# A change to a kernel

A Trainium2 kernel in raw Bass for eight cores. Each change is traced through the code before it is run; then its result is given, and at the end why.

## The inputs

From the reference program:

~~~python
kernel_name = 'mk_recurrent_d1_jaxref_r8_2e92ee'
~~~

The reference program's inputs, by name, type and shape, before any split over the cores:

~~~text
L0_attn_x: float32 [1, 1024, 512]
L0_attn_wq_a: float32 [192, 512]
L0_attn_q_norm_w: float32 [192]
L0_attn_wq_b: float32 [6144, 192]
L0_attn_wkv_a: float32 [128, 512]
L0_attn_kv_norm_w: float32 [64]
L0_attn_wkv_b: float32 [8192, 64]
L0_attn_wo: float32 [512, 4096]
L0_ffn_W_q: int32 [512, 512]
L0_ffn_scales: float32 [512, 32, 1]
L0_ffn_zeros: float32 [512, 32, 1]
L0_ffn_mask: int32 [512, 512]
L0_ffn_scale2: float32 [512, 1]
L0_ffn_bias: float32 [512]
~~~

## The kernel

This version passes the check below. Parts that the changes do not touch are left out, as marked.

~~~python
from contextlib import ExitStack
import numpy as np
import concourse.bass as bass
from concourse import mybir
ALU = mybir.AluOpType
ACT = mybir.ActivationFunctionType
AX = mybir.AxisListType
F32 = mybir.dt.float32
F32R = mybir.dt.float32r
F16 = mybir.dt.float16
I32 = mybir.dt.int32
NCORES = 8
P = 128
S, D = 1024, 512
NT, KT = S // P, D // P
NH, NOPE, ROPE, VD = 32, 128, 64, 128
QL, KL = 192, 64
QT = QL - P
HW = KL + ROPE
QROWS, KVROWS = NOPE + ROPE, NOPE + VD
NG, GS = 32, D // 32
LN_EPS, RMS_EPS = 1e-5, 1e-6
SCALE = float(np.float32(1.0) / np.sqrt(np.float32(QROWS)))
MASKED = -3.0e38
BANK = 512
RG = S // NT // NCORES
HPG = P // RG
NHG = NH // HPG
QUAD = 4
NQ = NH // QUAD
UNITS = NHG * NT
SHORTS, LONGS = [3, 0, 2, 1], [7, 4, 6, 5]
MIXED = [2, 4, 1, 7, 0, 6, 3, 5]
ATTEND = ([(hg, g) for hg in (0, 1) for g in SHORTS] + [(hg, g) for hg in (0, 1) for g in LONGS] +
          [(hg, g) for hg in (2, 3) for g in MIXED])
HEADS_OF = [hg for hg, _ in ATTEND]
GROUP = [g for _, g in ATTEND]
PAIR_HEADS = HEADS_OF[::2]
PAIRS_UNTIL = [max(k for k, of in enumerate(PAIR_HEADS) if of == hg) + 1 for hg in range(NHG)]
LONG = [g >= NT // 2 for g in GROUP]
CHUNKS_BEFORE = [sum(g // 4 + 1 for g in GROUP[:u]) for u in range(UNITS + 1)]
AHEAD = 3
def alike_before(u, back):
    alike = [v for v in range(u) if LONG[v] == LONG[u]]
    return alike[-back] if len(alike) >= back else None
PACK_MAIN, PACK_TAIL, PACK_K, PACK_PE = QUAD * P, QUAD * QT, QUAD * KL, 2 * QUAD * ROPE
PACK = PACK_MAIN + PACK_TAIL + PACK_K + PACK_PE
PAIR = 2
PACKS = 3
WO_OWN = 3
WO_RING = 10
O_RING = 4
Y_EARLY = (12, 13, 20)
LAST_Y = QUAD
EARLY_WORK = [("w", 0, 0), ("w", 1, 1), ("q", 0, 3), ("q", 1, 4), ("w", 2, 0), ("qt", 0, 1), ("qt", 1, 3), ("w", 3, 4),
              ("q", 2, 0), ("q", 3, 1)]
def schedule():
    before, after = [[] for _ in range(UNITS)], [[] for _ in range(UNITS)]
    slots = [
        (0, ("qt", 2, 0)), (0, ("qt", 3, 1)), (0, ("k", 4)), (1, ("w", 4, 0)), (1, ("k", 5)), (2, ("k", 6)), (3, ("q", 4, 1)),
        (3, ("k", 7)), (4, ("w", 5, 0)), (4, ("kt", 1)), (5, ("qt", 4, 1)), (6, ("q", 5, 0)), (7, ("w", 6, 1)), (8, ("qt", 5, 0)),
        (8, ("q", 6, 1)), (9, ("w", 7, 0)), (10, ("qt", 6, 1)), (10, ("q", 7, 0)), (11, ("qt", 7, 1)),
        (12, ("v", 0, 0)), (13, ("v", 1, 0)), (20, ("v", 2, 0)), (22, ("v", 3, 0)),
        (25, ("v", 4, 0)), (26, ("v", 5, 0)), (28, ("z", 0, 0)),
    ]
    for slot, item in slots:
        before[slot] += [item]
    y_slots = [14, 14, 16, 16, 17, 18, 18, 20, 22, 23, 23, 24, 24, 24, 24, 26, 26, 27, 28, 29, 30, 30, 31]
    for head, slot in enumerate(y_slots):
        (before if head in Y_EARLY else after)[slot] += [("y", head)]
    return before, after, y_slots
BEFORE, AFTER, Y_SLOTS = schedule()
def head_before(head):
    return head - WO_RING if head >= WO_RING else None
ROUND_HEADS, round_after = [[] for _ in range(UNITS + 1)], 0
for head in range(NH):
    before = head_before(head)
    free = 0 if before is None else Y_SLOTS[before] if before < len(Y_SLOTS) else UNITS
    round_after = max(round_after, min(UNITS, max(12 + head // 2, free + 1)))
    ROUND_HEADS[round_after].append(head)
GATE_FROM = 3
LAST_VALUES = [("v", NQ - 2, 0), ("v", NQ - 1, 2)]
BANKS = 5
BANK_USES = [[w for w in EARLY_WORK + [w for u in range(UNITS) for w in BEFORE[u] + AFTER[u] if len(w) == 3] + LAST_VALUES
              if w[2] == bank] for bank in range(BANKS)]
def f32(ap):
    return ap.bitcast(F32)
def swapped(ap):
    dims = " ".join("abc"[:len(ap.shape) - 2])
    return ap.rearrange(f"p {dims} (j e) -> p {dims} j e", e=2)[..., ::-1]
def build(nc, x, x_cols, x_own, wqa_t, wkv_a, own_tables, q_pack, wv_t, wo_t, w_int, w_mask, w_scale, w_zero,
          gate_rows, key_rope, own_mask, out):
    ctx = ExitStack()
    def sb(name, shape, dt=F32):
        return ctx.enter_context(nc.sbuf_tensor(name, shape, dt))
    def sem(name):
        return ctx.enter_context(nc.semaphore(name))
    ps_long = ctx.enter_context(nc.psum_tensor("ps_long", [P, 2 * BANK], F32))
    ps_short = ctx.enter_context(nc.psum_tensor("ps_short", [P, BANK], F32))
    ps_t = [ctx.enter_context(nc.psum_tensor(f"ps_t{i}", [P, BANK], F32)) for i in range(2)]
    ps_pv = ctx.enter_context(nc.psum_tensor("ps_pv", [P, BANK], F32))
    ps_gap = ctx.enter_context(nc.psum_tensor("ps_gap", [P, BANK], F32))
    ps_y = ctx.enter_context(nc.psum_tensor("ps_y", [P, BANK], F32))
    work_bank = [ps_gap, ps_y, ps_long[:, 0:BANK], ps_t[0], ps_t[1]]
    last_y = [w[:, 0:D // 2] for w in (ps_short, ps_long[:, BANK:2 * BANK])]
    ident = sb("ident", [P, P])
    causal = sb("causal", [P, S])
    rope_k = sb("rope_k", [P, 2, 2, NT // 2, ROPE])
    ln_eps, rms_eps = sb("ln_eps", [P, 1]), sb("rms_eps", [P, 1])
    rows_own = sb("rows_own", [P, 2 * ROPE + QL + KL])
    cos_q, sin_q = rows_own[:, 0:ROPE], rows_own[:, ROPE:2 * ROPE]
    qw_row, kvw_row = rows_own[:, 2 * ROPE:2 * ROPE + QL], rows_own[:, 2 * ROPE + QL:2 * ROPE + QL + KL]
    gate_pair = rope_k[:, :, :, :, :].rearrange("p h s t c -> p h (s t c)")
    scale2_row, bias_row = gate_pair[:, 0, :], gate_pair[:, 1, :]
    x_t = sb("x_t", [P, NT, D])
    w_gate = x_t[:, 0:KT, :]
    gate_mask = x_t[:, KT:2 * KT, :]
    w_gate_int, mask_int = w_gate.bitcast(I32), gate_mask.bitcast(I32)
    own = sb("own", [P, D])
    own_t = sb("own_t", [P, KT, P])
    gate = sb("gate", [P, D])
    k_hi, k_lo = sb("k_hi", [P, S], F32R), sb("k_lo", [P, S], F32R)
    v_parts = sb("v_parts", [P, NT, 2 * KL], F16)
    qn = sb("qn", [P, QL + QT])
    qn_hi, qn_lo = sb("qn_hi", [P, 2, P], F32R), sb("qn_lo", [P, 2, P], F32R)
    pack = [sb(f"pack{i}", [P, PACK]) for i in range(PACKS)]
    b_hi = [sb(f"b_hi{i}", [P, 2, QUAD, HW], F32R) for i in range(2)]
    b_lo = [sb(f"b_lo{i}", [P, QUAD, HW], F32R) for i in range(2)]
    q_row = [sb(f"q_row{i}", [P, QUAD, HW]) for i in range(2)]
    rot_a, rot_b = sb("rot_a", [P, QUAD, ROPE]), sb("rot_b", [P, QUAD, ROPE])
    turn_a, turn_b = sb("turn_a", [P, QUAD, ROPE]), sb("turn_b", [P, QUAD, ROPE])
    q_hi = [sb(f"q_hi{i}", [P, NT, HPG, RG], F32R) for i in range(NHG)]
    q_lo = [sb(f"q_lo{i}", [P, NT, HPG, RG], F32R) for i in range(NHG)]
    sm_long = [sb(f"sm_long{i}", [P, S]) for i in range(2)]
    sm_short = [sb(f"sm_short{i}", [P, BANK]) for i in range(2)]
    p_long = [sb(f"p_long{i}", [P, S]) for i in range(2)]
    p_short = [sb(f"p_short{i}", [P, BANK]) for i in range(2)]
    pt_hi_long = [sb(f"pt_hi_long{i}", [P, S], F16) for i in range(2)]
    pt_lo_long = [sb(f"pt_lo_long{i}", [P, S], F16) for i in range(2)]
    pt_hi_short = [sb(f"pt_hi_short{i}", [P, BANK], F16) for i in range(2)]
    pt_lo_short = [sb(f"pt_lo_short{i}", [P, BANK], F16) for i in range(2)]
    row_min, row_sum, row_rcp = sb("row_min", [P, UNITS]), sb("row_sum", [P, UNITS]), sb("row_rcp", [P, UNITS])
    o_row = [sb(f"o_row{i}", [P, 2 * KL]) for i in range(O_RING)]
    o_t = [sb(f"o_t{i}", [P, NT, HPG, RG]) for i in range(2)]
    wv = [sb(f"wv{i}", [P, HPG, VD]) for i in range(2)]
    oh_hi, oh_lo = sb("oh_hi", [P, HPG, P], F32R), sb("oh_lo", [P, HPG, P], F32R)
    wo_raw = [sb(f"wo_raw{i}", [P, QUAD, D]) for i in range(2)]
    wo_hi = [sb(f"wo_hi{i}", [P, D], F32R) for i in range(WO_OWN)]
    wo_lo = [sb(f"wo_lo{i}", [P, D], F32R) for i in range(WO_OWN)]
    wo_places = [(wo_hi[i][:, :], wo_lo[i][:, :]) for i in range(WO_OWN)]
    for w in b_hi:
        halves = w[:, :, :, :].rearrange("p s h c -> p s (h c)")
        wo_places += [(halves[:, 0, :], halves[:, 1, :])]
    wo_places += [tuple(w[:, :, :].rearrange("p h c -> p (h c)") for w in b_lo)]
    for hg in range(2):
        for w in (q_hi[hg], q_lo[hg]):
            flat = w[:, :, :, :].rearrange("p t h r -> p (t h r)")
            wo_places += [(flat[:, 0:D], flat[:, D:2 * D])]
    def wo_parts(head):
        return wo_places[head % WO_RING]
    gate_scale, gate_zero = wo_raw
    wqa = sm_long[0][:, 0:KT * QL].rearrange("p (k c) -> p k c", k=KT)
    k_rows = sm_long[1][:, :].rearrange("p (t c) -> p t c", t=NT)
    wkva = sm_short[0]
    wkva_c = gate[:, :].rearrange("p (k c) -> p k c", k=KT)
    x_rows = [w[:, i * HPG // 2:(i + 1) * HPG // 2, :].rearrange("p h c -> p (h c)") for w in wv for i in range(2)]
    x_rows += [wo_raw[0][:, i, :] for i in range(NT // 2)]
    own_n = p_short[0]
    result = p_short[0]
    squares, key_raw = [w[:, D:D + 4 * ROPE].rearrange("p (t c) -> p t c", t=4) for w in p_long]
    kv = [ps_long[:, j * BANK:(j + 1) * BANK].rearrange("p (t c) -> p t c", t=4) for j in range(2)]
    key_bank = [ps_short, ps_long[:, 0:BANK]]
    junk = sb("junk", [P, QL])
    wkva_stat, wkva_mv = sb("wkva_stat", [P, 6]), sb("wkva_mv", [P, 2])
    own_stat, own_mv = sb("own_stat", [P, 6]), sb("own_mv", [P, 2])
    own_rstd, own_rms = sb("own_rstd", [P, 1]), sb("own_rms", [P, 1])
    k_stat, k_mv = sb("k_stat", [P, NT, 6]), sb("k_mv", [P, NT, 2])
    k_scale, k_sq = sb("k_scale", [P, 2, NT]), sb("k_sq", [P, NT])
    act_warm = sb("act_warm", [P, 1])
    own_in, wqa_in, wkva_in, rows_in, mask_in = [sem(n) for n in ("own_in", "wqa_in", "wkva_in", "rows_in", "mask_in")]
    key_rope_in = [sem(f"key_rope_in{i}") for i in range(2)]
    x_in, x_t_in = [[sem(f"{name}{i}") for i in range(NT)] for name in ("x_in", "x_t_in")]
    pack_in = [sem(f"pack_in{i}") for i in range(PACKS)]
    wv_in = [sem(f"wv_in{i}") for i in range(2)]
    wo_in = [sem(f"wo_in{i}") for i in range(2)]
    gate_in, gate_rows_in = sem("gate_in"), sem("gate_rows_in")
    ident_ready, eps_ready, causal_ready = sem("ident_ready"), sem("eps_ready"), sem("causal_ready")
    own_step, own_std, own_n_ready, own_t_ready, own_t_taken = [sem(n) for n in (
        "own_step", "own_std", "own_n_ready", "own_t_ready", "own_t_taken")]
    qa_ready, qa_std, qa_step, qn_ready, qn_t_ready, qn_hi_ready, qn_done = [sem(n) for n in (
        "qa_ready", "qa_std", "qa_step", "qn_ready", "qn_t_ready", "qn_hi_ready", "qn_done")]
    wkva_step, wkva_t_ready, wkva_ready = sem("wkva_step"), sem("wkva_t_ready"), sem("wkva_ready")
    k_stats, k_mv_ready, squares_ready, k_sq_ready, k_sum_ready, k_scale_std, k_scale_ready = [sem(n) for n in (
        "k_stats", "k_mv_ready", "squares_ready", "k_sq_ready", "k_sum_ready", "k_scale_std", "k_scale_ready")]
    kv_ready = sem("kv_ready")
    key_raw_ready, key_rot, key_turned, key_lat_ready, k_rows_ready, k_t_ready, k_hi_ready, k_done = [sem(n) for n in (
        "key_raw_ready", "key_rot", "key_turned", "key_lat_ready", "k_rows_ready", "k_t_ready", "k_hi_ready", "k_done")]
    v_hi_ready, v_ready = sem("v_hi_ready"), sem("v_ready")
    qw_ready, qw_hi, qw_done, pe_hi, pe_lo = [sem(n) for n in ("qw_ready", "qw_hi", "qw_done", "pe_hi", "pe_lo")]
    qp_ready, qp_taken, q_rot, q_rows, qt_ready, qt_hi, qt_done = [sem(n) for n in (
        "qp_ready", "qp_taken", "q_rot", "q_rows", "qt_ready", "qt_hi", "qt_done")]
    scores_ready, masked_ready, probs_ready, rcp_ready = [sem(n) for n in ("scores_ready", "masked_ready", "probs_ready", "rcp_ready")]
    pt_ready, pt_hi, pt_done, pv_ready, o_taken = [sem(n) for n in ("pt_ready", "pt_hi", "pt_done", "pv_ready", "o_taken")]
    ot_ready, ot_taken, vp_ready, oh_hi_ready, oh_done = [sem(n) for n in ("ot_ready", "ot_taken", "vp_ready", "oh_hi_ready", "oh_done")]
    turn_ready, second_rows = sem("turn_ready"), sem("second_rows")
    wo_hi_ready, wo_done, y_ready = sem("wo_hi_ready"), sem("wo_done"), sem("y_ready")
    mask_ready, zero_taken, scaled, deq_done = sem("mask_ready"), sem("zero_taken"), sem("scaled"), sem("deq_done")
    z_ready, z_taken, z_biased, gate_ready = sem("z_ready"), sem("z_taken"), sem("z_biased"), sem("gate_ready")
    gated, own_added, result_ready, out_done = sem("gated"), sem("own_added"), sem("result_ready"), sem("out_done")
    def unit_buffers(u):
        b = sum(LONG[v] == LONG[u] for v in range(u)) % 2
        if LONG[u]:
            return ps_long, sm_long[b], p_long[b], pt_hi_long[b], pt_lo_long[b]
        return ps_short, sm_short[b], p_short[b], pt_hi_short[b], pt_lo_short[b]
    def by_group(k):
        return sorted((2 * k, 2 * k + 1), key=lambda u: GROUP[u])
    def by_row(i, tiles):
        return k_scale[:, i, tiles].unsqueeze(2).to_broadcast([P, 4, KL])
    def half_columns(half):
        return slice(half * D // 2, (half + 1) * D // 2)
    def score_start(g):
        return P if g == 4 else 0
    def wait_taken(eng, item):
        kind, j, _ = item
        if kind == "w":
            eng.wait_ge(qw_done, j + 1)
        elif kind == "q":
            eng.wait_ge(qp_taken, j + 1)
        elif kind == "qt":
            eng.wait_ge(qt_done, j + 1)
        elif kind == "v":
            eng.wait_ge(oh_done, j + 1)
        else:
            eng.wait_ge(z_taken, 1)
    def wait_bank_free(eng, item):
        uses = BANK_USES[item[2]]
        at = uses.index(item)
        if at > 0:
            wait_taken(eng, uses[at - 1])
        elif item[2] == 1:
            eng.wait_ge(wkva_ready, 1)
        elif item[2] == 2:
            eng.wait_ge(masked_ready, UNITS)
    def by_quad(table):
        return table.unsqueeze(1).to_broadcast([P, QUAD, ROPE])
    def pairs(w):
        return w.rearrange("p h (j e) -> p h j e", e=2)
    def wait_pack(eng, j):
        eng.wait_ge(pack_in[j % PACKS], 16 * (j // PACKS + 1))
    def wait_rope_lows(eng, j):
        eng.wait_ge(pe_lo, 2 * (j + 1))
    def wait_rows(eng, j):
        if j % 2:
            eng.wait_ge(second_rows, j // 2 + 1)
        else:
            eng.wait_ge(q_rows, j // 2 + 1)
    def pack_parts(j):
        w, tail, keys, rope = pack[j % PACKS], PACK_MAIN, PACK_MAIN + PACK_TAIL, PACK - PACK_PE
        return w[:, 0:tail], w[:, tail:keys], w[:, keys:rope], w[:, rope:PACK].rearrange("p (s h c) -> p s h c", s=2, h=QUAD)
    def tail_rows(w, odd):
        halves = [w[rows, 1, :, :].rearrange("p (q o) c -> p q o c", o=PAIR)[:, :, odd, :] for rows in (slice(0, QT), slice(QT, P))]
        return halves[::-1] if odd else halves
    def rope_tails(j):
        return pack_parts(j)[3][QT:P, 1], b_hi[j % 2][QT:P, 1, :, KL:HW]
    def tail_products(bank, odd):
        at = work_bank[bank][odd * QT:(odd + 1) * QT, QUAD * KL:2 * QUAD * KL]
        return at.rearrange("p (q o c) -> p q o c", q=QUAD // PAIR, o=PAIR)[:, :, odd, :]
    block = ctx.enter_context(nc.Block())
    @block.sync
    def _(sp):
        def load_pack(j):
            if j >= PACKS:
                sp.wait_ge(qw_ready, j - PACKS + 1)
                wait_rope_lows(sp, j - PACKS)
            sp.dma_start(pack[j % PACKS][:, :], q_pack[j]).then_inc(pack_in[j % PACKS], 16)
        def load_wv(hg):
            if hg < 2:
                sp.wait_ge(k_stats, NT // 2)
            else:
                sp.wait_ge(vp_ready, 2 * (hg - 1))
            sp.dma_start(wv[hg % 2][:, :, :], wv_t[hg]).then_inc(wv_in[hg % 2], 16)
        def load_wo(q):
            if q < 2:
                sp.wait_ge(deq_done, KT)
            else:
                sp.wait_ge(wo_done, QUAD * (q - 1))
            sp.dma_start(wo_raw[q % 2][:, :, :], wo_t[q]).then_inc(wo_in[q % 2], 16)
        def load_own():
            sp.dma_start(own[:, :], x_own).then_inc(own_in, 16)
        def load_key_weights():
            sp.dma_start(wkva[:, :], wkv_a).then_inc(wkva_in, 16)
        def load_query_weights():
            sp.dma_start(wqa, wqa_t).then_inc(wqa_in, 16)
        def load_own_tables():
            sp.dma_start(rows_own[:, :], own_tables).then_inc(rows_in, 16)
        def load_own_mask():
            sp.dma_start(causal[:, S - P:S], own_mask).then_inc(mask_in, 16)
        def load_key_rope(half):
            sp.dma_start(rope_k[:, half, :, :, :], key_rope[half]).then_inc(key_rope_in[half], 16)
        def load_x(i):
            sp.dma_start(x_rows[i], x[i * P:(i + 1) * P, :]).then_inc(x_in[i], 16)
        def load_x_t(i):
            sp.dma_start(x_t[:, i, :], x_cols[i]).then_inc(x_t_in[i], 16)
        load_own()
        load_key_weights()
        load_pack(0)
        load_x_t(0)
        load_query_weights()
        load_x_t(1)
        load_own_tables()
        load_pack(1)
        load_x_t(2)
        load_x_t(3)
        for i in range(4):
            load_x(i)
        load_key_rope(0)
        load_own_mask()
        load_pack(2)
        load_pack(3)
        for i in range(4, NT):
            load_x_t(i)
            load_x(i)
        load_key_rope(1)
        load_pack(4)
        load_pack(5)
        load_wv(0)
        load_pack(6)
        load_pack(7)
        sp.wait_ge(k_stats, NT)
        sp.dma_start(gate_scale[:, :, :], w_scale).then_inc(gate_in, 16)
        sp.dma_start(gate_zero[:, :, :], w_zero).then_inc(gate_in, 16)
        sp.wait_ge(kv_ready, NT)
        sp.dma_start(w_gate_int, w_int).then_inc(gate_in, 16)
        sp.dma_start(mask_int, w_mask).then_inc(gate_in, 16)
        sp.wait_ge(k_rows_ready, 4)
        sp.dma_start(gate_pair, gate_rows).then_inc(gate_rows_in, 16)
        load_wv(1)
        load_wo(0)
        load_wo(1)
        load_wo(2)
        load_wo(3)
        load_wv(2)
        load_wo(4)
        load_wo(5)
        load_wv(3)
        load_wo(6)
        load_wo(7)
        for half in range(2):
            cols = half_columns(half)
            sp.wait_ge(result_ready, half + 1)
            sp.dma_start(out[:, cols], result[:, cols]).then_inc(out_done, 16)
        sp.wait_ge(out_done, 32)
    @block.tensor
    def _(pe):
        def split_product(dst, a_hi, a_lo, w_hi, w_lo, first=True, last=True):
            pe.matmul(dst, a_hi, w_hi, start=first, stop=False)
            pe.matmul(dst, a_hi, w_lo, start=False, stop=False)
            return pe.matmul(dst, a_lo, w_hi, start=False, stop=last)
        def query_weights(j, bank):
            dst = work_bank[bank]
            main, tail, wk, _ = pack_parts(j)
            wait_pack(pe, j)
            for h in range(QUAD):
                keys = slice(h * KL, (h + 1) * KL)
                pe.matmul(dst[:, keys], main[:, h * P:(h + 1) * P], wk[:, keys], start=True, stop=True)
            for pair in range(QUAD // PAIR):
                both = slice(pair * PAIR * KL, (pair + 1) * PAIR * KL)
                mm = pe.matmul(dst[:, QUAD * KL + pair * P:QUAD * KL + (pair + 1) * P], tail[:, both], wk[:, both],
                               start=True, stop=True)
            mm.then_inc(qw_ready, 1)
        def queries(j, bank):
            pe.wait_ge(qw_done, j + 1)
            wait_rope_lows(pe, j)
            if j == 0:
                pe.wait_ge(qn_done, 1)
            dst = work_bank[bank][:, :]
            flat = lambda w: w.rearrange("p h c -> p (h c)")
            hi, lo, tail = flat(b_hi[j % 2][:, 0, :, :]), flat(b_lo[j % 2][:, :, :]), flat(b_hi[j % 2][:, 1, :, :])
            pe.matmul(dst, qn_hi[:, 0, :], hi, start=True, stop=False)
            pe.matmul(dst, qn_hi[:, 0, :], lo, start=False, stop=False)
            pe.matmul(dst, qn_lo[:, 0, :], hi, start=False, stop=False)
            pe.matmul(dst, qn_hi[:, 1, :], tail, start=False, stop=False)
            pe.matmul(dst, qn_lo[:, 1, :], tail, start=False, stop=True).then_inc(qp_ready, 1)
        def query_transposes(j, bank):
            wait_rows(pe, j)
            for h in range(QUAD):
                mm = pe.transpose(work_bank[bank][:, h * P:(h + 1) * P], q_row[j % 2][:, h, :], ident[:, :])
            mm.then_inc(qt_ready, 1)
        def value_products(j, bank):
            hg, half = j // 2, j % 2
            pe.wait_ge(ot_taken, PAIRS_UNTIL[hg])
            pe.wait_ge(wv_in[hg % 2], 16 * (hg // 2 + 1))
            for i in range(QUAD):
                h = half * QUAD + i
                mm = pe.matmul(work_bank[bank][:, i * P:(i + 1) * P], wv[hg % 2][:, h, :], o_t[hg % 2][:, :, h, :],
                               start=True, stop=True)
            mm.then_inc(vp_ready, 1)
        def gate_product(bank):
            pe.wait_ge(deq_done, KT)
            for k in range(KT):
                mm = pe.matmul(work_bank[bank][:, :], own_t[:, k, :], w_gate[:, k, :], start=k == 0, stop=k == KT - 1)
            mm.then_inc(z_ready, 1)
        def attended_transposes(k):
            pe.wait_ge(o_taken, 2 * k + 2)
            for i, u in enumerate(by_group(k)):
                mm = pe.transpose(ps_pv[:, i * P:(i + 1) * P], o_row[u % O_RING][:, :], ident[:, :])
            mm.then_inc(ot_ready, 1)
        def output_product(head, dst=None, cols=slice(0, D)):
            if head % QUAD == 0:
                pe.wait_ge(oh_done, head // QUAD + 1)
            if head % PAIR == 0:
                pe.wait_ge(wo_done, head + PAIR)
            if head == 0:
                wait_taken(pe, [w for w in BANK_USES[1]][-1])
            h, (w_hi, w_lo) = head % HPG, wo_parts(head)
            split_product(ps_y[:, :] if dst is None else dst, oh_hi[:, h, :], oh_lo[:, h, :], w_hi[:, cols], w_lo[:, cols],
                          first=head in (0, NH - LAST_Y), last=head in (NH - LAST_Y - 1, NH - 1)).then_inc(y_ready, 1)
        def work(item):
            if len(item) == 3:
                wait_bank_free(pe, item)
            if item[0] == "k":
                key_product(item[1])
            elif item[0] == "kt":
                key_transposes(item[1])
            elif item[0] == "w":
                query_weights(item[1], item[2])
            elif item[0] == "q":
                queries(item[1], item[2])
            elif item[0] == "qt":
                query_transposes(item[1], item[2])
            elif item[0] == "v":
                value_products(item[1], item[2])
            elif item[0] == "z":
                gate_product(item[2])
            else:
                output_product(item[1])
        def scores(u):
            hg, g = ATTEND[u]
            if u == HEADS_OF.index(hg):
                pe.wait_ge(qt_done, 2 * hg + 2)
            if u == 0:
                pe.wait_ge(k_done, 1)
            if u == LONG.index(True):
                pe.wait_ge(k_done, 2)
            if (v := alike_before(u, 1)) is not None:
                pe.wait_ge(masked_ready, v + 1)
            dst, width, start = unit_buffers(u)[0], (g + 1) * P, score_start(g)
            rows = lambda w: w[hg][:, g, :, :].rearrange("p h r -> p (h r)")
            for c in range(0, start + width, BANK):
                at, end = max(c, start), max(min(c + BANK, start + width), c + 2 * P)
                keys = slice(at - start, end - start)
                mm = split_product(dst[:, at:end], rows(q_hi), rows(q_lo), k_hi[:, keys], k_lo[:, keys])
            mm.then_inc(scores_ready, 1)
        def prob_transposes(u):
            g, probs = GROUP[u], unit_buffers(u)[2]
            pe.wait_ge(probs_ready, u + 1)
            for c in range(g // 4 + 1):
                k = CHUNKS_BEFORE[u] + c
                if k >= 2:
                    pe.wait_ge(pt_done, k - 1)
                else:
                    wait_taken(pe, BANK_USES[3 + k][-1])
                for b in range(4 * c, min(4 * c + 4, g + 1)):
                    mm = pe.transpose(ps_t[k % 2][:, (b % 4) * P:(b % 4 + 1) * P], probs[:, b * P:(b + 1) * P], ident[:, :])
                mm.then_inc(pt_ready, 1)
        def weighted_latents(u):
            g = GROUP[u]
            hi, lo = unit_buffers(u)[3:5]
            if u % 2:
                pe.wait_ge(o_taken, u)
            elif u >= 2:
                pe.wait_ge(ot_taken, u // 2)
            for b in range(g + 1):
                if b % 4 == 0:
                    pe.wait_ge(pt_done, CHUNKS_BEFORE[u] + b // 4 + 1)
                blk = slice(b * P, (b + 1) * P)
                pe.matmul(ps_pv[:, 0:2 * KL], hi[:, blk], v_parts[:, b, :], start=b == 0, stop=False)
                mm = pe.matmul(ps_pv[:, 0:KL], lo[:, blk], v_parts[:, b, 0:KL], start=False, stop=b == g)
            mm.then_inc(pv_ready, 1)
        def key_product(i):
            pe.wait_ge(x_t_in[i], 16)
            if i == 0:
                pe.wait_ge(wkva_ready, 1)
            for k in range(KT):
                mm = pe.matmul(kv[i // 4][:, i % 4, :], x_t[:, i, k * P:(k + 1) * P], wkva_c[:, k, :], start=k == 0, stop=k == KT - 1)
            mm.then_inc(kv_ready, 1)
        def key_transposes(half):
            pe.wait_ge(k_rows_ready, 2 * half + 2)
            for t in range(4):
                mm = pe.transpose(key_bank[half][:, t * P:(t + 1) * P], k_rows[:, 4 * half + t, :], ident[:, :])
            mm.then_inc(k_t_ready, 1)
        def query_latent_transposes():
            pe.wait_ge(qn_ready, 1)
            for part in range(2):
                mm = pe.transpose(ps_short[:, part * P:(part + 1) * P], qn[:, part * P:(part + 1) * P], ident[:, :])
            mm.then_inc(qn_t_ready, 1)
        def warm_up(products):
            pe.wait_ge(ident_ready, 2)
            for _ in range(products):
                pe.transpose(ps_t[0][:, 0:P], ident[:, :], ident[:, :])
        def own_transposes():
            pe.wait_ge(own_n_ready, 1)
            for k in range(KT):
                mm = pe.transpose(ps_short[:, k * P:(k + 1) * P], own_n[:, k * P:(k + 1) * P], ident[:, :])
            mm.then_inc(own_t_ready, 1)
        def key_weight_transposes():
            pe.wait_ge(wkva_step, 3)
            for k in range(KT):
                mm = pe.transpose(ps_y[:, k * P:(k + 1) * P], wkva[:, k * P:(k + 1) * P], ident[:, :])
            mm.then_inc(wkva_t_ready, 1)
        def own_products():
            pe.wait_ge(own_t_taken, 1)
            pe.wait_ge(wqa_in, 16)
            for k in range(KT):
                mm = pe.matmul(ps_pv[:, 0:QL], own_t[:, k, :], wqa[:, k, :], start=k == 0, stop=k == KT - 1)
            mm.then_inc(qa_ready, 1)
        warm_up(16)
        own_transposes()
        key_weight_transposes()
        work(EARLY_WORK[0])
        key_product(0)
        own_products()
        key_product(1)
        work(EARLY_WORK[1])
        key_product(2)
        query_latent_transposes()
        key_product(3)
        for item in EARLY_WORK[2:6]:
            work(item)
        key_transposes(0)
        work(EARLY_WORK[6])
        scores(0)
        work(EARLY_WORK[7])
        scores(1)
        work(EARLY_WORK[8])
        prob_transposes(0)
        scores(2)
# ... lines 538 to 568 left out
    def _(act):
# ... lines 570 to 591 left out
        def round_rope_weights(j):
            wait_pack(act, j)
            if j >= 2:
                act.wait_ge(qp_ready, j - 1)
            act.copy(b_hi[j % 2][:, :, :, KL:HW], pack_parts(j)[3]).then_inc(pe_hi, 1)
        def query_weights_taken(j, bank):
            hi = b_hi[j % 2]
            act.wait_ge(qw_ready, j + 1)
            act.copy(hi[:, 0, :, 0:KL], work_bank[bank][:, 0:QUAD * KL].rearrange("p (h c) -> p h c", h=QUAD))
            for odd in range(PAIR):
                op = act.copy(tail_rows(hi, odd)[0][:, :, 0:KL], tail_products(bank, odd))
            op.then_inc(qw_hi, 1)
        def attended_columns(k):
            act.wait_ge(ot_ready, k + 1)
            hg, (low, high) = PAIR_HEADS[k], [GROUP[u] for u in by_group(k)]
            if hg >= 2:
                act.wait_ge(vp_ready, 2 * (hg - 1))
            act.copy(o_t[hg % 2][:, low:high + 1:high - low, :, :].rearrange("p t h r -> p t (h r)"),
                     ps_pv[:, 0:2 * P].rearrange("p (t c) -> p t c", t=2)).then_inc(ot_taken, 1)
        def softmax_exp(u):
            _, masked, probs, _, _ = unit_buffers(u)
            width = (GROUP[u] + 1) * P
            act.wait_ge(masked_ready, u + 1)
            if (v := alike_before(u, 2)) is not None:
                act.wait_ge(pt_ready, CHUNKS_BEFORE[v + 1])
            act.activation(probs[:, 0:width], masked[:, 0:width], ACT.Exp, scale=-1.0, bias=row_min[:, u:u + 1],
                           accum_out=row_sum[:, u:u + 1]).then_inc(probs_ready, 1)
        def prob_parts(u):
            g, hi = GROUP[u], unit_buffers(u)[3]
            if (v := alike_before(u, 2)) is not None:
                act.wait_ge(pv_ready, v + 1)
            for c in range(g // 4 + 1):
                k = CHUNKS_BEFORE[u] + c
                width = min(BANK, (g + 1) * P - c * BANK)
                act.wait_ge(pt_ready, k + 1)
                act.copy(hi[:, c * BANK:c * BANK + width], ps_t[k % 2][:, 0:width]).then_inc(pt_hi, 1)
        def attended_rows(u):
            act.wait_ge(pv_ready, u + 1)
            act.wait_ge(rcp_ready, u + 1)
            if u >= O_RING:
                act.wait_ge(ot_ready, (u - O_RING) // 2 + 1)
            act.activation(o_row[u % O_RING][:, :], ps_pv[:, 0:2 * KL], ACT.Copy,
                           scale=row_rcp[:, u:u + 1]).then_inc(o_taken, 1)
        def mask_numbers(k):
            if k == 0:
                act.wait_ge(gate_in, 64)
            act.copy(gate_mask[:, k, :], mask_int[:, k, :]).then_inc(mask_ready, 1)
        act.wait_ge(eps_ready, 2)
        act.activation(act_warm[:, :], ln_eps[:, :], ACT.Sqrt)
        def own_deviations():
            act.wait_ge(own_step, 2)
            act.activation(own_rstd[:, :], own_mv[:, 1:2], ACT.Sqrt, bias=ln_eps[:, :]).then_inc(own_std, 1)
        def own_taken():
            act.wait_ge(own_t_ready, 1)
            act.copy(own_t[:, :, :], ps_short[:, :].rearrange("p (k t) -> p k t", k=KT)).then_inc(own_t_taken, 1)
        def key_weights_taken():
            act.wait_ge(wkva_t_ready, 1)
            act.copy(wkva_c, ps_y[:, :].rearrange("p (k c) -> p k c", k=KT)).then_inc(wkva_ready, 1)
        def query_norm_squares():
            act.wait_ge(qa_ready, 1)
            act.activation(junk[:, :], ps_pv[:, 0:QL], ACT.Square, accum_out=own_rms[:, :]).then_inc(qa_std, 1)
            act.wait_ge(qa_std, 1)
            act.activation(own_rms[:, :], own_rms[:, :], ACT.Sqrt, scale=1.0 / QL, bias=rms_eps[:, :]).then_inc(qa_std, 1)
        def query_latents_taken():
            act.wait_ge(qn_t_ready, 1)
            act.copy(qn_hi[:, :, :], ps_short[:, 0:2 * P].rearrange("p (s t) -> p s t", s=2)).then_inc(qn_hi_ready, 1)
        def key_squares(half):
            act.wait_ge(kv_ready, 4 * half + 4)
            if half:
                act.wait_ge(k_sq_ready, 1)
            act.activation(squares, kv[half][:, :, 0:KL], ACT.Square, scale=KL ** -0.5).then_inc(squares_ready, 1)
        def key_rope_columns(half):
            act.wait_ge(kv_ready, 4 * half + 4)
            if half:
                act.wait_ge(key_turned, 1)
            act.copy(key_raw, kv[half][:, :, KL:HW]).then_inc(key_raw_ready, 1)
        def key_scales(half):
            tiles = slice(4 * half, 4 * half + 4)
            act.wait_ge(k_sum_ready, 2 * half + 2)
            act.activation(k_scale[:, :, tiles], k_scale[:, :, tiles], ACT.Sqrt).then_inc(k_scale_std, 1)
        def keys_taken(half):
            act.wait_ge(k_t_ready, half + 1)
            act.copy(k_hi[:, half * BANK:(half + 1) * BANK], key_bank[half][:, :]).then_inc(k_hi_ready, 1)
# ... lines 675 to 699 left out
        for u in range(UNITS):
# ... lines 701 to 713 left out
            if u == 4:
                keys_taken(1)
            if GATE_FROM <= u < GATE_FROM + KT:
                mask_numbers(u - GATE_FROM)
        attended_columns(UNITS // 2 - 1)
        for item in LAST_VALUES:
# ... lines 720 to 723 left out
    def _(dve):
# ... lines 725 to 761 left out
        def row_reciprocal(u):
            dve.wait_ge(probs_ready, u + 1)
            dve.reciprocal(row_rcp[:, u:u + 1], row_sum[:, u:u + 1]).then_inc(rcp_ready, 1)
        def prob_rests(u):
            g = GROUP[u]
            hi, lo = unit_buffers(u)[3:5]
            for c in range(g // 4 + 1):
                k = CHUNKS_BEFORE[u] + c
                width = min(BANK, (g + 1) * P - c * BANK)
                cols = slice(c * BANK, c * BANK + width)
                dve.wait_ge(pt_hi, k + 1)
                dve.tensor_tensor(lo[:, cols], ps_t[k % 2][:, 0:width], hi[:, cols], ALU.subtract).then_inc(pt_done, 1)
        def query_weight_rests(j, bank):
            hi, lo = b_hi[j % 2], b_lo[j % 2]
            dve.wait_ge(qw_hi, j + 1)
            dve.tensor_tensor(lo[:, :, 0:KL], work_bank[bank][:, 0:QUAD * KL].rearrange("p (h c) -> p h c", h=QUAD),
                              f32(hi[:, 0, :, 0:KL]), ALU.subtract)
            for odd in range(PAIR):
                high, low = [w[:, :, 0:KL] for w in tail_rows(hi, odd)]
                op = dve.tensor_tensor(low, tail_products(bank, odd), f32(high), ALU.subtract)
            op.then_inc(qw_done, 1)
        def round_output_weights(head):
            q = head // QUAD
            dve.wait_ge(wo_in[q % 2], 16 * (q // 2 + 1))
            if (before := head_before(head)) is not None:
                dve.wait_ge(y_ready, before + 1)
            elif head >= WO_OWN + 3:
                dve.wait_ge(scores_ready, 2 * PAIRS_UNTIL[(head - WO_OWN - 3) // 2])
            elif head >= WO_OWN:
                dve.wait_ge(qp_ready, NQ)
            dve.tensor_copy(wo_parts(head)[0], wo_raw[q % 2][:, head % QUAD, :]).then_inc(wo_hi_ready, 1)
        def zero_off(k):
            dve.wait_ge(gate_in, 64)
            dve.tensor_tensor(w_gate[:, k, :], w_gate_int[:, k, :], gate_zero[:, k, :], ALU.subtract).then_inc(zero_taken, 1)
        def own_statistics():
            dve.wait_ge(own_in, 16)
            dve.bn_stats(own_stat[:, :], own[:, :]).then_inc(own_step, 1)
            dve.wait_ge(own_step, 1)
            dve.bn_aggr(own_mv[:, :], own_stat[:, :]).then_inc(own_step, 1)
        def own_rows_normalised():
            dve.wait_ge(own_std, 1)
            dve.reciprocal(own_rstd[:, :], own_rstd[:, :]).then_inc(own_step, 1)
            dve.wait_ge(own_step, 3)
            dve.tensor_scalar(own_n[:, :], own[:, :], own_mv[:, 0:1], own_rstd[:, :], ALU.subtract, ALU.mult).then_inc(own_n_ready, 1)
        def key_weight_statistics():
            dve.wait_ge(wkva_in, 16)
            dve.bn_stats(wkva_stat[:, :], wkva[:, :]).then_inc(wkva_step, 1)
            dve.wait_ge(wkva_step, 1)
            dve.bn_aggr(wkva_mv[:, :], wkva_stat[:, :]).then_inc(wkva_step, 1)
        def key_weights_centred():
            dve.wait_ge(wkva_step, 2)
            dve.tensor_scalar(wkva[:, :], wkva[:, :], wkva_mv[:, 0:1], None, ALU.subtract).then_inc(wkva_step, 1)
        def query_rows(j):
            rope = q_row[j % 2][:, :, KL:HW]
            dve.wait_ge(qp_taken, j + 1)
            dve.wait_ge(rows_in, 16)
            dve.tensor_tensor(turn_a[:, :, :], rope, by_quad(cos_q), ALU.mult).then_inc(turn_ready, 1)
            dve.tensor_tensor(pairs(turn_b[:, :, :]), swapped(rope), pairs(by_quad(sin_q)), ALU.mult).then_inc(turn_ready, 1)
            dve.wait_ge(turn_ready, 2 * (j // 2 + 1))
            dve.tensor_tensor(rope, turn_a[:, :, :], turn_b[:, :, :], ALU.add).then_inc(second_rows, 1)
        def key_statistics(i):
            dve.wait_ge(x_in[i], 16)
            dve.bn_stats(k_stat[:, i, :], x_rows[i]).then_inc(k_stats, 1)
        def key_variances(half):
            for i in range(4 * half, 4 * half + 4):
                dve.wait_ge(k_stats, i + 1)
                dve.bn_aggr(k_mv[:, i, :], k_stat[:, i, :]).then_inc(k_mv_ready, 1)
        def key_sums(half):
            tiles = slice(4 * half, 4 * half + 4)
            dve.wait_ge(squares_ready, half + 1)
            dve.tensor_reduce(k_sq[:, tiles], squares, AX.X, ALU.add).then_inc(k_sq_ready, 1)
        def key_norms(half):
            tiles = slice(4 * half, 4 * half + 4)
            dve.wait_ge(k_mv_ready, 4 * half + 4)
            dve.tensor_scalar(k_scale[:, 0, tiles], k_mv[:, tiles, 1], LN_EPS, None, ALU.add).then_inc(k_sum_ready, 1)
            dve.wait_ge(k_sum_ready, 2 * half + 1)
            dve.wait_ge(k_sq_ready, half + 1)
            dve.scalar_tensor_tensor(out=k_scale[:, 1, tiles], in0=k_scale[:, 0, tiles], scalar=RMS_EPS, in1=k_sq[:, tiles],
                                     op0=ALU.mult, op1=ALU.add).then_inc(k_sum_ready, 1)
        def query_latents():
            dve.wait_ge(qa_std, 2)
            dve.reciprocal(own_rms[:, :], own_rms[:, :]).then_inc(qa_step, 1)
            dve.wait_ge(qa_step, 1)
            dve.wait_ge(rows_in, 16)
            dve.scalar_tensor_tensor(out=qn[:, 0:QL], in0=ps_pv[:, 0:QL], scalar=own_rms[:, :], in1=qw_row,
                                     op0=ALU.mult, op1=ALU.mult).then_inc(qa_step, 1)
            dve.wait_ge(qa_step, 2)
            dve.tensor_copy(qn[:, QL:QL + QT], qn[:, P:QL]).then_inc(qn_ready, 1)
        def query_latent_rests():
            dve.wait_ge(qn_hi_ready, 1)
            dve.tensor_tensor(qn_lo[:, :, :], ps_short[:, 0:2 * P].rearrange("p (s t) -> p s t", s=2), f32(qn_hi[:, :, :]),
                              ALU.subtract).then_inc(qn_done, 1)
        def key_reciprocals(half):
            tiles = slice(4 * half, 4 * half + 4)
            dve.wait_ge(k_scale_std, half + 1)
            dve.reciprocal(k_scale[:, :, tiles], k_scale[:, :, tiles]).then_inc(k_scale_ready, 1)
        def key_latents(half):
            tiles = slice(4 * half, 4 * half + 4)
            dve.wait_ge(k_scale_ready, half + 1)
            dve.tensor_tensor(k_rows[:, tiles, 0:KL], kv[half][:, :, 0:KL], by_row(1, tiles), ALU.mult).then_inc(key_lat_ready, 1)
        def key_rope_scaled(half):
            tiles = slice(4 * half, 4 * half + 4)
            rope = k_rows[:, tiles, KL:HW]
            dve.wait_ge(k_scale_ready, half + 1)
            dve.wait_ge(key_turned, half + 1)
            dve.tensor_tensor(rope, rope, by_row(0, tiles), ALU.mult).then_inc(k_rows_ready, 1)
        def key_weights(half):
            latents = k_rows[:, 4 * half:4 * half + 4, 0:KL]
            dve.wait_ge(key_lat_ready, half + 1)
            dve.wait_ge(rows_in, 16)
            dve.tensor_tensor(latents, latents, kvw_row.unsqueeze(1).to_broadcast([P, 4, KL]), ALU.mult).then_inc(k_rows_ready, 1)
        def key_rests(half):
            cols = slice(half * BANK, (half + 1) * BANK)
            dve.wait_ge(k_hi_ready, half + 1)
            dve.tensor_tensor(k_lo[:, cols], key_bank[half][:, :], f32(k_hi[:, cols]), ALU.subtract).then_inc(k_done, 1)
# ... lines 877 to 905 left out
        for u in range(UNITS):
# ... lines 907 to 918 left out
            if u == 4:
# ... lines 920 to 923 left out
                key_rests(1)
            if GATE_FROM <= u < GATE_FROM + KT:
                zero_off(u - GATE_FROM)
            for item in BEFORE[u] + AFTER[u]:
                work(item)
# ... lines 929 to 947 left out
    def _(pool):
# ... lines 949 to 955 left out
        def rope_weights(j):
            hi, lo = b_hi[j % 2], b_lo[j % 2]
            pool.wait_ge(pe_hi, j + 1)
            pool.tensor_tensor(lo[:, :, KL:HW], pack_parts(j)[3][:, 0], f32(hi[:, 0, :, KL:HW]), ALU.subtract).then_inc(pe_lo, 1)
            raw, low = rope_tails(j)
            pool.wait_ge(pe_lo, 2 * j + 1)
            pool.tensor_tensor(low, raw, f32(low), ALU.subtract).then_inc(pe_lo, 1)
            pool.wait_ge(pe_lo, 2 * j + 2)
        def query_rows(j):
            rope = q_row[j % 2][:, :, KL:HW]
            pool.wait_ge(qp_taken, j + 1)
            if j == 0:
                pool.wait_ge(rows_in, 16)
            pool.tensor_tensor(rot_a[:, :, :], rope, by_quad(cos_q), ALU.mult).then_inc(q_rot, 1)
            pool.tensor_tensor(pairs(rot_b[:, :, :]), swapped(rope), pairs(by_quad(sin_q)), ALU.mult).then_inc(q_rot, 1)
            pool.wait_ge(q_rot, 2 * (j // 2 + 1))
            pool.tensor_tensor(rope, rot_a[:, :, :], rot_b[:, :, :], ALU.add).then_inc(q_rows, 1)
            pool.wait_ge(q_rows, j // 2 + 1)
        def output_weights(head):
            q, (w_hi, w_lo) = head // QUAD, wo_parts(head)
            w = wo_raw[q % 2][:, head % QUAD, :]
            pool.wait_ge(wo_hi_ready, head + 1)
            pool.tensor_tensor(w_lo, w, f32(w_hi), ALU.subtract).then_inc(wo_done, 1)
        def dequantise(k):
            if k == 0:
                pool.wait_ge(gate_in, 64)
            pool.wait_ge(zero_taken, k + 1)
            pool.tensor_tensor(w_gate[:, k, :], w_gate[:, k, :], gate_scale[:, k, :], ALU.mult).then_inc(scaled, 1)
            pool.wait_ge(scaled, k + 1)
            pool.wait_ge(mask_ready, k + 1)
            pool.tensor_tensor(w_gate[:, k, :], w_gate[:, k, :], gate_mask[:, k, :], ALU.mult).then_inc(deq_done, 1)
        def key_rows_turned(half):
            tiles = slice(4 * half, 4 * half + 4)
            pool.wait_ge(key_raw_ready, half + 1)
            pool.wait_ge(key_rope_in[half], 16)
            cos, sin = rope_k[:, half, 0, :, :], rope_k[:, half, 1, :, :]
            pool.tensor_tensor(rot_a[:, :, :], key_raw, cos, ALU.mult).then_inc(key_rot, 1)
            pool.tensor_tensor(pairs(rot_b[:, :, :]), swapped(key_raw), pairs(sin), ALU.mult).then_inc(key_rot, 1)
            pool.wait_ge(key_rot, 2 * half + 2)
            pool.tensor_tensor(k_rows[:, tiles, KL:HW], rot_a[:, :, :], rot_b[:, :, :], ALU.add).then_inc(key_turned, 1)
            pool.wait_ge(key_turned, half + 1)
        def value_parts(half):
            tiles = slice(4 * half, 4 * half + 4)
            pool.wait_ge(k_rows_ready, 2 * half + 2)
            pool.tensor_copy(v_parts[:, tiles, 0:KL], k_rows[:, tiles, 0:KL]).then_inc(v_hi_ready, 1)
            pool.wait_ge(v_hi_ready, half + 1)
            pool.tensor_tensor(v_parts[:, tiles, KL:2 * KL], k_rows[:, tiles, 0:KL], v_parts[:, tiles, 0:KL],
                               ALU.subtract).then_inc(v_ready, 1)
# ... lines 1004 to 1011 left out
        for u in range(UNITS):
# ... lines 1013 to 1021 left out
            for head in ROUND_HEADS[u]:
                output_weights(head)
            if GATE_FROM <= u < GATE_FROM + KT:
                dequantise(u - GATE_FROM)
            if ("z", 0, 0) in BEFORE[u]:
                pool.wait_ge(z_taken, 1)
# ... lines 1028 to 1031 left out
def rope_tables():
    freqs = np.float32(1.0) / np.power(np.float32(10000.0), np.arange(0, ROPE, 2, dtype=np.float32) / np.float32(ROPE))
    angles = np.outer(np.arange(S, dtype=np.float32), freqs.astype(np.float32))
    cos = np.repeat(np.cos(angles), 2, axis=1).astype(np.float32)
    sin = np.repeat(np.sin(angles), 2, axis=1).astype(np.float32)
    sin[:, 0::2] *= np.float32(-1.0)
    return cos, sin
def own_rows(w, core):
    return np.ascontiguousarray(w.reshape(P, NCORES, -1)[:, core])
def by_partition(w):
    return np.ascontiguousarray(w.reshape(-1, P, w.shape[-1]).transpose(1, 0, 2))
def kernel(**inputs):
# ... lines 1044 to 1086 left out
    args = {name: nc.dram_tensor(name, w.shape, mybir.dt.from_np(w.dtype), kind="ExternalInput").ap()
            for name, w in in_maps[0].items()}
    out = nc.dram_tensor("out", (P, D), F32, kind="ExternalOutput").ap()
# ... lines 1090 to 1093 left out
~~~

## The check

Each version is built for the chip and then run in the instruction-level simulator with its race detector on. The run must end, and the outputs must be finite and agree with the reference within bounds. A version can fail by a data race, a semaphore race, a deadlock, NaN or inf, wrong values, a read of memory that it has not written, or a refusal by the build. The simulator fills memory that was never written with NaN and refuses most reads of bytes that still belong to an earlier tile.

## Change 1, to the kernel above

~~~diff
--- before.py
+++ after.py
@@ -78,7 +78,7 @@
     free = 0 if before is None else Y_SLOTS[before] if before < len(Y_SLOTS) else UNITS
     round_after = max(round_after, min(UNITS, max(12 + head // 2, free + 1)))
     ROUND_HEADS[round_after].append(head)
-GATE_FROM = 3
+GATE_FROM = 9
 LAST_VALUES = [("v", NQ - 2, 0), ("v", NQ - 1, 2)]
 BANKS = 5
 BANK_USES = [[w for w in EARLY_WORK + [w for u in range(UNITS) for w in BEFORE[u] + AFTER[u] if len(w) == 3] + LAST_VALUES
@@ -322,18 +322,18 @@
             load_x(i)
         load_key_rope(1)
         load_pack(4)
-        load_pack(5)
         load_wv(0)
-        load_pack(6)
-        load_pack(7)
         sp.wait_ge(k_stats, NT)
         sp.dma_start(gate_scale[:, :, :], w_scale).then_inc(gate_in, 16)
+        load_pack(5)
         sp.dma_start(gate_zero[:, :, :], w_zero).then_inc(gate_in, 16)
         sp.wait_ge(kv_ready, NT)
         sp.dma_start(w_gate_int, w_int).then_inc(gate_in, 16)
+        load_pack(6)
         sp.dma_start(mask_int, w_mask).then_inc(gate_in, 16)
         sp.wait_ge(k_rows_ready, 4)
         sp.dma_start(gate_pair, gate_rows).then_inc(gate_rows_in, 16)
+        load_pack(7)
         load_wv(1)
         load_wo(0)
         load_wo(1)
~~~

### Trace

1. Hunks in order.
 - `GATE_FROM = 9`, was 3. This moves `mask_numbers` (ACT), `zero_off` (DVE) and `dequantise` (GpSimd) from units 3..6 to units 9..12. It touches `w_gate`, `gate_mask`, `gate_scale`, `gate_zero` and the semaphores `mask_ready`, `zero_taken`, `scaled`, `deq_done`.
 - `load_pack(5)` moves behind `load_wv(0)`, the `k_stats` wait and the gate_scale DMA (pack[2]).
 - `load_pack(6)` moves behind the `kv_ready` wait and the w_int DMA (pack[0]).
 - `load_pack(7)` moves behind the `k_rows_ready` wait and the gate_rows DMA (pack[1]).

2. Can the moved pack 5 stall SP? It waits for `qw_ready` 3 and `pe_lo` 6. `qw_ready` 3 comes from ("w",2,0), which is EARLY_WORK[4] and reads pack 2, loaded earlier. Ahead of it on SP stands `sp.wait_ge(k_stats, NT)`, which is fed by x loads 0..7, all issued before. Its reader ("w",5,0) sits at slot 4. The printed lines show no cycle.

3. Pack 6 waits for `qw_ready` 4 and `pe_lo` 8, that is ("w",3,4), EARLY_WORK[7]. The new gate ahead is `kv_ready` 8, whose last product is ("k",7) at slot 3. The reader ("w",6,1) sits at slot 7, so every PE increment needed precedes it in PE order.

4. Pack 7 waits for `qw_ready` 5, from ("w",4,0) at slot 1, and `pe_lo` 10. The new gate is `k_rows_ready` 4, from the second half's `key_rope_scaled` and `key_weights`. Their call sites are left out. PE's `key_transposes(1)` at slot 4 already waits on `k_rows_ready` 4, and ("w",7,0) is only at slot 9, so PE cannot reach it without that value. Closed on the PE side by that wait.

5. Are gate bytes overwritten or read early after the move? `gate_in` reaches 64 only after all four DMAs, and every user waits for 64 directly or through `zero_taken`. Among printed loads, the next into `wo_raw` is `load_wo(0)`, held by `sp.wait_ge(deq_done, KT)`. The data stays whole; that same wait now needs its timing traced.

6. Who raises `deq_done`? Only `dequantise(k)` in the printed code, on GpSimd: k = 0 at u = 9, k = 1 at u = 10, k = 2 at u = 11, k = 3 at u = 12. So `deq_done` 4 needs the call at u = 12.

7. What stands ahead of it on GpSimd? The loop body reads `for head in ROUND_HEADS[u]: output_weights(head)` and then `if GATE_FROM <= u < GATE_FROM + KT: dequantise(u - GATE_FROM)`. Running ROUND_HEADS by hand:
 - head 0: `head_before` is None, free = 0, max(12 + 0, 1) = 12, min with 32 = 12, so ROUND_HEADS[12] gets 0.
 - head 1: 12 + 0 = 12, also in ROUND_HEADS[12].
 - head 2: 12 + 1 = 13. Head 9: 12 + 4 = 16.
 Thus at u = 12 `output_weights(0)` precedes `dequantise(3)`.

8. What does `output_weights(0)` need? `pool.wait_ge(wo_hi_ready, 1)`. The increment is in DVE's `round_output_weights(0)`, which first does `dve.wait_ge(wo_in[0], 16)`. That comes from `load_wo(0)`, where q = 0 < 2 takes `sp.wait_ge(deq_done, KT)` with KT = 4. At this point `deq_done` is 3, and the fourth increment is queued behind the GpSimd wait. The cycle is: GpSimd waits for DVE, DVE for the DMA, SP for GpSimd.

9. Could another path break the cycle? `wo_hi_ready` is raised in no other printed function, and `wo_in[0]` only by `load_wo`. `load_wo(0)` is the first load on that semaphore. Where DVE calls `round_output_weights` is left out, but no position helps, since the DMA itself is not issued. With the former value 3, `dequantise(3)` ran at u = 6, six units before head 0, so the cycle was absent.

10. Do ACT and DVE reach units 9..12 for the other gate parts? `zero_off(3)` at u = 12 waits on `gate_in`, which fills well before, and `mask_numbers(3)` only follows the wait on it in `mask_numbers(0)`. They do not matter, since GpSimd never reaches `dequantise(3)`. PE would then stall at its first output product on `wo_done` 2, and `gate_product` at slot 28 would never see `deq_done` 4.

11. Weighing: the moved pack loads show no fault in the printed lines. The cycle of steps 6 to 8 follows from program order on one engine and holds on every schedule. Nothing found earlier gives a race or bad data. The forecast is a hang at unit 12, with GpSimd stuck on `wo_hi_ready`.

Verdict before the run: it deadlocks (chance of passing: 2 in 100).

### Result

The version deadlocked.

~~~text
DeadlockException: Deadlock detected!
simulate(): machine quiescent with 22 timeline(s) still parked — deadlock:
  core 0 I-106: parked on SemWait { wait: SyncWait { sync_type: semaphore, id: 202, ant_name: Some("deq_done"), wait_mode: sem_ge_imm, wait_value: Some(4), wait_reg: None }, receive_overhead_ns: 0 }
  core 0 I-1711: parked on SemWait { wait: SyncWait { sync_type: semaphore, id: 181, ant_name: Some("masked_ready"), wait_mode: sem_ge_imm, wait_value: Some(17), wait_reg: None }, receive_overhead_ns: 4 }
  core 0 I-2240: parked on SemWait { wait: SyncWait { sync_type: semaphore, id: 128, ant_name: Some("wo_in0"), wait_mode: sem_ge_imm, wait_value: Some(16), wait_reg: None }, receive_overhead_ns: 7 }
  core 0 I-2617: parked on SemWait { wait: SyncWait { sync_type: semaphore, id: 196, ant_name: Some("wo_hi_ready"), wait_mode: sem_ge_imm, wait_value: Some(1), wait_reg: None }, receive_overhead_ns: 35 }
  core 0 I-788: parked on SemWait { wait: SyncWait { sync_type: semaphore, id: 186, ant_name: Some("pt_done"), wait_mode: sem_ge_imm, wait_value: Some(21), wait_reg: None }, receive_overhead_ns: 29 }
[cut]
~~~

## Trying a fix

Steps 6 to 8 found this. The message's wo_hi_ready 1 is GpSimd in output_weights(0), wo_in0 16 is DVE in round_output_weights(0), and deq_done 4 is SP in load_wo(0). GATE_FROM = 9 set it off; the last dequantise has to precede unit 12 on both engines.

~~~diff
--- before.py
+++ after.py
@@ -79,5 +79,5 @@
     round_after = max(round_after, min(UNITS, max(12 + head // 2, free + 1)))
     ROUND_HEADS[round_after].append(head)
-GATE_FROM = 9
+GATE_FROM = 8
 LAST_VALUES = [("v", NQ - 2, 0), ("v", NQ - 1, 2)]
 BANKS = 5
~~~

The gate parts now run at units 8 to 11, so dequantise(3) precedes output_weights(0), which stays in unit 12, and deq_done reaches 4 without it. Swapping the GpSimd calls alone could leave zero_off(3) behind the DVE rounding. The pack loads stay moved. The remaining risk is that left-out DVE lines round head 0 before zero_off(3) in unit 11; matching unit numbers make that unlikely. Chance of passing: 88 in 100.

The patched version passed the check.

The pass confirms that `deq_done` reaches 4 before head 0 is needed; no chip ran it. It cures the fault and gives up one unit of the deferral. "has to precede unit 12 on both engines" is too strong: `dequantise` is on GpSimd alone, and unit 12 would do with both it and `zero_off(3)` ahead of head 0's calls, another place to mend. DVE's rounding unit was a guess at left-out lines.

## Why change 1 failed

Each engine meets its waits in program order, as the code shows, so all the work that brings `deq_done` to the 4 of `sp.wait_ge(deq_done, KT)` must be reachable without passing a wait for head 0's weights. Before the change, `GATE_FROM = 3` ended the gate work at u = 6. A chip would hang too, because the Trainium skill's page on debugging hangs names an unsatisfiable set of semaphore waits as a cause (not run).

The trace in hindsight. Steps 6 to 8 decided it. Step 10 is false in "PE would then stall at its first output product on `wo_done` 2". PE parked earlier, on `pt_done` 21. CHUNKS_BEFORE[14] is 8 + 6 × 2 = 20, so 21 is asked for by `weighted_latents(14)` at b = 0 or by `prob_transposes(15)` at its first chunk, k = 22; head 0's product is in AFTER[14] and was not reached. Step 9 left the DVE call site open; the message shows the DVE wait was reached. Steps 2 to 4 rested partly on left-out call sites; the patched version keeps the moved pack loads, which settles them for the check.

To carry over. When work that releases a buffer is moved to later loop trips, compute the trip of its last increment and compare it with the first trip in which the same engine waits for the buffer's next contents or for something made from them. Do the same on every engine whose work that increment needs. In a shared trip, the statement order within the body decides.
